# A change to a kernel

A Trainium2 kernel in raw Bass. Each change is traced through the code before it is run; then its result is given, and at the end why.

## The inputs

From the reference program:

~~~python
kernel_name = 'mk_adaln_d1_jaxref_r4_69b49a'
~~~

The reference program's inputs, by name, type and shape:

~~~text
L0_attn_out: float32 [4, 2048, 256]
L0_attn_Ww: float32 [256, 256]
L0_attn_Wr: float32 [256, 256]
L0_attn_decay: float32 [4]
L0_attn_log_alpha: float32 [4]
L0_ffn_w1_w: float32 [1024, 256]
L0_ffn_w1_s: float32 [1024]
L0_ffn_w2_w: float32 [1024, 256]
L0_ffn_w2_s: float32 [1024]
L0_ffn_h1_w: float32 [1024, 1024]
L0_ffn_h1_s: float32 [1024]
L0_ffn_h2_w: float32 [1024, 1024]
L0_ffn_h2_s: float32 [1024]
L0_ffn_w3_w: float32 [256, 1024]
L0_ffn_w3_s: float32 [256]
L0_c: float32 [4, 256]
L0_wmod: float32 [256, 1536]
~~~

## The kernel

This version passes the check below. Parts that the changes do not touch are left out, as marked.

~~~python
from contextlib import ExitStack
import numpy as np
import concourse.bass as bass
from concourse import mybir
F32 = mybir.dt.float32
F32R = mybir.dt.float32r
I32 = mybir.dt.int32
U16 = mybir.dt.uint16
ACT = mybir.ActivationFunctionType
ALU = mybir.AluOpType
AX = mybir.AxisListType
P = 128
B, T, D = 4, 2048, 256
H, DH, C = 4, 64, 64
HID = 1024
KT = D // P
HK = HID // P
NB = B // 2
NP = NB * (H // 2)
STEPS = T // C
TOK = NB * P
HB = C // 2
SB = 8
FS = SB - 1
FS_ROWS = {1: (7, 6), 2: (5, 4), 3: (3, 2, 1)}
# ... lines 26 to 31 stand in the diff
BLK_H2 = BLK_H1 + HK * HK
BLK_W3 = BLK_H2 + HK * HK
BLOCKS = BLK_W3 + HK * KT
SLOT = 8
SLOTS = BLOCKS // SLOT
UNIT_SLOTS = 2
CO_E, CO_DIST, CO_ID = 0, 1, 2
# ... lines 39 to 72 left out
def adaln_block(nc, x, wts, wv, wr, wmod, cT, scales, s3, decay, const, out):
    with ExitStack() as ctx:
        def sb(name, shape, dt=F32, c=ctx):
            return c.enter_context(nc.sbuf_tensor(name, [P] + list(shape), dt))
        def sem(name):
            return ctx.enter_context(nc.semaphore(name))
        def sems(name, n):
            return [sem(f"{name}{i}") for i in range(n)]
        main(nc, ctx, sb, sem, sems, x, wts, wv, wr, wmod, cT, scales, s3, decay, const, out)
def main(nc, ctx, sb, sem, sems, x, wts, wv, wr, wmod, cT, scales, s3, decay, const, out):
    pow_dram = nc.dram_tensor("decay_powers", (H, P), F32, kind="Internal").ap()
    duo = [ctx.enter_context(nc.psum_tensor(f"duo{i}", [P, 2, 512], F32)) for i in range(2)]
    solo = [ctx.enter_context(nc.psum_tensor(f"solo{i}", [P, 512], F32)) for i in range(2)]
    mlp = [ctx.enter_context(nc.psum_tensor(f"mlp{i}", [P, 512], F32)) for i in range(2)]
# ... lines 87 to 89 left out
    wv_sb = sb("wv_sb", [KT, D])
# ... lines 91 to 104 left out
    state = sb("state", [NP, 2, DH])
    rT = [sb(f"rT{i}", [NP, 2, C + 1]) for i in range(2)]
# ... lines 107 to 133 left out
    x_in, x_next = sem("x_in"), sem("x_next")
    decay_in, first_in, const_in, c_in, small_in = sem("decay_in"), sem("first_in"), sem("const_in"), sem("c_in"), sem("small_in")
    wmod_in, hi_in = sems("wmod_in", 2), sems("hi_in", SLOTS // UNIT_SLOTS)
    exp_ready, gamma_ready, pow_ready = sem("exp_ready"), sem("gamma_ready"), sem("pow_ready")
    pow_turned, pow_row, pow_out, pow_in, pow_full = sem("pow_turned"), sem("pow_row"), sem("pow_out"), sem("pow_in"), sem("pow_full")
    gate_done, gates_wide = sem("gate_done"), sem("gates_wide")
    rounded, checked, flag_col, flag_row, flag_set = sems("rounded", 2), sem("checked"), sem("flag_col"), sem("flag_row"), sem("flag_set")
    spread_done, mod_full, gates_spread, col_full = (sem(k) for k in (
        "spread_done", "mod_full", "gates_spread", "col_full"))
    shift_ready, gates_ready, cols_ready, near_tables, tables_ready, heads_ready, wr_ready = (sem(k) for k in (
        "shift_ready", "gates_ready", "cols_ready", "near_tables", "tables_ready", "heads_ready", "wr_ready"))
    pool_done, cleared, warm_set = sem("pool_done"), sem("cleared"), sem("warm_set")
    ident = con[:, CO_ID:CO_ID + P]
    st1 = sb("st1", [NB, 6])
    mv1 = sb("mv1", [NB, 2])
    ve1 = sb("ve1", [NB])
    rstd1 = sb("rstd1", [NB])
    h = sb("h", [NB, D])
    r = sb("r", [NB, D])
    ss = sb("ss", [NB * H])
# ... lines 154 to 166 stand in the diff
    sub_term = sb("sub_term", [2 * NP, SB])
    step_and_inv = sb("step_and_inv", [2, 2 * NP, HB])
    step_n, first_inv_t = (step_and_inv[:, i] for i in range(2))
    inv = sb("inv", [2 * NP, HB])
    diag = sb("diag", [2 * NP, C])
# ... lines 172 to 177 left out
    x1 = [sb(f"x1_{i}", [NB, D]) for i in range(2)]
# ... lines 179 to 182 left out
    xn2 = sb("xn2", [NB, D])
# ... lines 184 to 186 left out
    y = sb("y", [NB, D])
    unused = sb("unused", [1])
    w_full = sb("w_full", [SLOT, P])
    ln1_stats, ln1_mv, ln1_ve, ln1_rstd = sem("ln1_stats"), sem("ln1_mv"), sem("ln1_ve"), sem("ln1_rstd")
    h_mid, h_ready, sq_ready, ss_ready = sem("h_mid"), sem("h_ready"), sem("sq_ready"), sem("ss_ready")
    ss_floor, rinv_ready, r_ready, gah_ready, base_ready = (sem(k) for k in (
        "ss_floor", "rinv_ready", "r_ready", "gah_ready", "base_ready"))
# ... lines 194 to 199 stand in the diff
    low_ready, rows_ready, term_ready, sub_ready = sem("low_ready"), sem("rows_ready"), sem("term_ready"), sem("sub_ready")
    inv_ready, inv_t_ready, inv_moved, diag_ready = sem("inv_ready"), sem("inv_t_ready"), sem("inv_moved"), sem("diag_ready")
    step_full, step_ready, square_turned, square_ready = (sem(k) for k in (
        "step_full", "step_ready", "square_turned", "square_ready"))
    first_full, first_ready, rest_full = sem("first_full"), sem("first_ready"), sem("rest_full")
    mi_full, mi_ready, own_full, own_ready = sem("mi_full"), sem("mi_ready"), sem("own_full"), sem("own_ready")
    pred_full, inter_full, u_ready, vn_full, vn_ready, ds_full, state_ready = (sem(k) for k in (
        "pred_full", "inter_full", "u_ready", "vn_full", "vn_ready", "ds_full", "state_ready"))
    state_decayed = sem("state_decayed")
    o_state_ready, oT_ready, ao_full, ao_scaled, x1_ready = sem("o_state_ready"), sem("oT_ready"), sem("ao_full"), sem("ao_scaled"), sem("x1_ready")
    ln2_stats, ln2_mv, ln2_ve, ln2_rstd, xn2_ready = (sem(k) for k in (
        "ln2_stats", "ln2_mv", "ln2_ve", "ln2_rstd", "xn2_ready"))
    h2T_full, h2_ready, xh_ready, xl_ready = sem("h2T_full"), sem("h2_ready"), sem("xh_ready"), sem("xl_ready")
    l_full, l_act, l_ready = sems("l_full", 3), sems("l_act", 3), sems("l_ready", 3)
    prod_ready, l1_hi = sem("prod_ready"), sem("l1_hi")
    y_full, y_mid, y_ready = sems("y_full", NB), sems("y_mid", NB), sem("y_ready")
    y_out = sem("y_out")
    y_last = sems("y_last", NB)
    w_in = sem("w_in")
    y_half = sems("y_half", NB)
    layers = [(name, m, 0) for name in ("l1", "l2", "l3") for m in range(HK)]
    late = [("l3", m, 0) for m in range(HK)]
    def listed(first, columns, between):
        items = list(first)
# ... lines 224 to 246 stand in the diff
        ("intra", 0), ("fs", 0), ("fs", 1), ("fs", 2), ("fs", 3), ("expand", 0), ("far", 0), ("stats", 0, 1), ("check", 2), ("n", 1),
        ("warm", WARM_LINK), ("n", 2), ("warm", WARM_LINK), ("n", 3), ("heads", 1), ("warm", WARM_LINK), ("norm", 0, 1), ("round", 0), ("square", 0, 1), ("length", 0, 1),
        ("solve", 0), ("check", 3), ("unit", 0, 1), ("wr", 0), ("keys", 0), ("solve", 1), ("start", 0, 1), ("check", 4), ("round", 1), ("residual", 0), ("state", 0),
        ("gram", 1, 1), ("rg", 0, 1), ("intra", 0, 1), ("check", 5), ("fs", 0, 1), ("attn_out", 0), ("values", 0, 1), ("pred", 0, 1), ("warm_end", WARM_FLAG))]
    opening = [(*item, 0) for item in (
        ("norm2", 0), ("turn", 0), ("fs", 1), ("flag", 0), ("u", 0), ("flag", 1), ("ln2", 0), ("ln2", 1), ("parts", 0), ("residual", 0),
        ("round", 2), ("silu", 0))]
    second = listed([], layers[:2 * HK], {
        ("l1", 0): [("fs", 2, 0)],
        ("l1", 2): [("fs", 3, 0)],
        ("l1", 4): [("expand", 0, 0), ("far", 0, 0)],
        ("l1", 7): [("n", 1, 0), ("stats", 0, 1)],
        ("l2", 0): [("round", 3, 0), ("n", 2, 0), ("norm", 0, 1)],
# ... lines 260 to 265 left out
        ("l2", 7): [("round", 10, 0), ("values", 0, 1), ("norm2", 0, 1), ("gram", 0, 1), ("intra", 0, 1), ("residual", 0, 1)],
    })
    third = listed([], late + layers[:2 * HK], {
        ("l3", 0): [("round", 11, 0), ("fs", 0, 0)],
        ("l3", 1): [("round", 12, 0), ("pred", 0, 0), ("turn", 0, 0), ("u", 0, 0), ("fs", 1, 0)],
        ("l3", 2): [("round", 13, 0), ("fs", 2, 0)],
        ("l3", 3): [("fs", 3, 0)],
        ("l3", 4): [("ln2", 0, 0), ("expand", 0, 0), ("stats", 0, 1)],
        ("l3", 5): [("ln2", 1, 0)],
        ("l3", 6): [("n", 1, 0), ("far", 0, 0), ("norm", 0, 1), ("residual", 0, 1), ("square", 0, 1)],
        ("l3", 7): [("parts", 0, 0), ("silu", 0, 0), ("length", 0, 1), ("n", 2, 0), ("y", 0, 0), ("unit", 0, 1), ("y", 1, 0), ("n", 3, 0)],
        ("l1", 0): [("start", 0, 1)],
        ("l1", 2): [("gram", 0, 1), ("intra", 0, 1)],
# ... lines 279 to 288 stand in the diff
        return words.bitcast(U16).rearrange("p (n two) -> p two n", two=2)[:, 0, :]
    def walk(part, n, g, items):
        for name, k, ahead in items:
            a = n + ahead
            if isinstance(n, int):
                if (name, k, ahead) in late or name == "y":
                    happens = 2 <= n <= STEPS + 1
                elif name in ("l1", "l2", "norm2", "turn", "ln2", "parts", "silu"):
                    happens = 1 <= n <= STEPS
                else:
                    happens = a < STEPS
# ... lines 300 to 304 left out
    def begun(n, items):
        if items is mixed:
            return min(n + 2, STEPS) if isinstance(n, int) else n + 2
        return 3 if items is third else n + 1
# ... lines 309 to 311 left out
    def run(eng, step):
        step(1, 1, second)
        step(2, 0, third)
        passes = (STEPS - 5) // PASS
        with nc.Fori(0, passes, engines=(eng.engine,), hint_back_edge=True) as i:
            for j in range(PASS):
                step(PASS * i + 3 + j, (3 + j) % 2, mixed)
        for n in range(3 + PASS * passes, STEPS + 2):
            step(n, n % 2, mixed)
    def after(eng, semaphore, value):
        if not isinstance(value, int) or value > 0:
            eng.wait_ge(semaphore, value)
# ... lines 324 to 329 stand in the diff
        return y if second_one(a) else xin
    def h_of(a):
        return x1[1] if second_one(a) else h
    def turned_h(a):
        return mlp[0][:] if second_one(a) else duo[0][:, 0, :]
# ... lines 335 to 337 left out
        bank = mlp[e] if second_one(a) else duo[1][:, e, :]
        return bank[:, 0:NP * (C + 1)].rearrange("p (q n) -> p q n", n=C + 1)
    gated = [mlp[0], mlp[1], solo[0]]
    def nth(n, k):
        return HK * n - (HK - 1 - k)
# ... lines 343 to 350 left out
    unit = {key[:2]: u for u, key in enumerate(layers)} | {("y", b): 3 * HK + 2 * b for b in range(NB)}
    def units_done(m, u):
        return UNITS * m - (UNITS - 1 - u)
    def store_last(eng, c):
        for b in range(NB):
            eng.wait_ge(y_last[b], 1)
            eng.dma_start(tokens(out, c, STEPS - 1)[:, b:b + 1, :], y[half(c), b:b + 1, :]).then_inc(y_out, 16)
    with nc.Block() as block:
        @block.sync
        def _(sp):
# ... lines 361 to 364 left out
            def load_layers(m):
                for k in range(HK):
                    if k == 0:
                        after(sp, y_full[NB - 1], m - 1)
                    else:
                        sp.wait_ge(l_full[0], nth(m, k - 1))
                    load([(KT * i, w + KT * k, KT) for i, w in enumerate((BLK_W1, BLK_W2))])
                for k in range(HK):
                    if k == 0:
                        sp.wait_ge(l_full[0], nth(m, HK - 1))
                    else:
                        sp.wait_ge(l_full[1], nth(m, k - 1))
                    load([(0, BLK_H1 + HK * k, HK)])
            def load_late(m):
                for k in range(HK):
                    if k == 0:
                        sp.wait_ge(l_full[1], nth(m, HK - 1))
                    else:
                        sp.wait_ge(l_full[2], nth(m, k - 1))
                    load([(0, BLK_H2 + HK * k, HK)])
            def load_last(m):
                for k in range(NB):
                    if k == 0:
                        sp.wait_ge(l_full[2], nth(m, HK - 1))
# ... lines 389 to 393 left out
            def program(general):
                run(sp, lambda *args: step(general, *args))
# ... lines 396 to 401 left out
                sp.wait_ge(keys_in, 64 * (n + 1))
                for c in range(2):
                    sp.dma_start(last[C * c:C * c + 1], r[C * c + C - 1:C * c + C]).then_inc(last_in, 16)
            def move_inverse(a):
# ... lines 406 to 411 stand in the diff
            def attention(a, p):
                sp.wait_ge(base_ready, a + 1)
                if not isinstance(a, int) or a + 1 < STEPS:
                    load_tokens(a + 1)
                sp.wait_ge(r_ready, a + 1)
                keys(p)
# ... lines 418 to 429 stand in the diff
                        move_inverse(n + 1)
                    if not whole and n == STEPS + 1:
                        store_last(sp, 0)
                    else:
                        sp.wait_ge(y_ready, n - 1)
                        for c in range(2):
                            sp.dma_start(tokens(out, c, n - 2), y[half(c)]).then_inc(y_out, 16)
                if general and (whole or n <= STEPS):
# ... lines 438 to 443 stand in the diff
            sp.dma_start(con[:, CO_FIRST:CO_N], const[:, CO_FIRST:CO_N]).then_inc(const_in, 16)
            sp.wait_ge(wmod_in[1], 16)
            for i in range(SLOTS // UNIT_SLOTS):
                if i >= 2:
# ... lines 448 to 455 left out
                if i == 4:
                    sp.wait_ge(cleared, 1)
                    sp.wait_ge(r_ready, 1)
# ... lines 459 to 463 left out
            sp.wait_ge(r_ready, 2)
# ... lines 465 to 472 left out
            sp.wait_ge(y_out, 32 * (STEPS + 1))
        @block.gpsimd
        def _(pool):
            def rsqrt(dst, src, done):
                pool.tensor_tensor(dst[:], src[:], minus_half[:, 0:src.shape[1]], ALU.pow).then_inc(done, 1)
            def stats(a):
                pool.wait_ge(ln1_ve, a + 1)
                rsqrt(rstd1, ve1, ln1_rstd)
            def length(a):
# ... lines 482 to 487 left out
            def step(n, g, items):
                def part(name, k, a, p):
                    now = a + 1
                    if name == "round":
                        for u in ROUNDS_POOL.get(k, ()):
                            slot = slice(SLOT * u, SLOT * (u + 1))
                            pool.wait_ge(checked, u // UNIT_SLOTS + 1)
                            pool.tensor_copy(w_hi[:, slot, :], w_raw[:, slot, :]).then_inc(rounded[1], 1)
# ... lines 496 to 501 left out
                    if name == "residual":
                        if items is alone:
                            pool.wait_ge(gates_ready, NB)
                        if items is alone:
                            pool.wait_ge(r_ready, 2)
                        if items is opening:
                            pool.wait_ge(xl_ready, n)
                        pool.wait_ge(h_ready, now)
# ... lines 510 to 513 left out
                    if name == "rg":
                        if items is alone:
                            pool.wait_ge(heads_ready, 1)
                        pool.wait_ge(rT_ready, now)
                        pool.tensor_tensor(rg[:].rearrange("p (b q) c n -> p b (q c) n", b=NB),
                                           rT[p][:].rearrange("p (b q) c n -> p b (q c) n", b=NB)[:, :, :, 1:C + 1],
                                           head_decay[:].rearrange("p q c n -> p (q c) n").unsqueeze(1).to_broadcast([P, NB, H, C]),
                                           ALU.mult).then_inc(rg_ready, 1)
# ... lines 522 to 529 left out
                    if name == "l1":
                        pool.wait_ge(l1_hi, nth(n, k))
# ... lines 532 to 570 left out
        def _(act):
            def block_diagonal(a):
# ... lines 573 to 577 left out
                ins.then_inc(diag_ready, 1)
            def new_values(a):
                act.wait_ge(vn_full, a + 1)
                act.copy(vn[:].rearrange("p q e n -> p (q e n)"), solo[1][:]).then_inc(vn_ready, 1)
            def step(n, g, items):
                def part(name, k, a, p):
# ... lines 584 to 590 left out
                    if name == "round":
                        for u in ROUNDS_ACT.get(k, ()):
                            slot = slice(SLOT * u, SLOT * (u + 1))
                            act.wait_ge(checked, u // UNIT_SLOTS + 1)
                            act.copy(w_hi[:, slot, :], w_raw[:, slot, :]).then_inc(rounded[0], 1)
                    if name == "spread":
                        act.wait_ge(gate_done, 5)
                        act.copy(gate_cols[:].rearrange("p g k b n -> p (g k b) n"),
                                 gate_col[:].rearrange("p g k b -> p (g k b)").unsqueeze(2).to_broadcast([P, 2 * KT * B, C])).then_inc(gates_wide, 1)
                    if name == "gates":
                        for b in range(NB):
                            act.wait_ge(gates_spread, b + 1)
                            act.copy(mods[:, b, 2:4, :], mlp[b][:].rearrange("p (k d) -> p k d", k=2)).then_inc(gates_ready, 1)
                        act.wait_ge(cols_ready, 1)
# ... lines 605 to 611 stand in the diff
                    if name == "gram":
                        act.wait_ge(gram_full, now)
                        after(act, far_ready, a)
                        for e in range(2):
                            act.copy(gram[:, e], grams(a, e)[:, :, 0:C]).then_inc(gram_ready[e], 1)
                    if name == "n" and k == 3:
                        block_diagonal(a)
                    if name == "lead" or name == "solve" and k == 0:
                        act.wait_ge(own_full, now)
                        act.copy(vn[:].rearrange("p q e n -> p (q e n)"), solo[1][:]).then_inc(own_ready, 1)
                        act.wait_ge(mi_full, now)
                        act.activation(mi[:].rearrange("p k n -> p (k n)"), duo[0][:, 1, 2 * NP * HB:4 * NP * HB], ACT.Copy, scale=-1.0).then_inc(mi_ready, 1)
                    if name == "old":
                        act.wait_ge(inter_full, a)
                        act.copy(o_state[:].rearrange("p (b q) n -> p b (q n)", b=NB), duo[1][:, :, NP * DH:2 * NP * DH]).then_inc(o_state_ready, 1)
# ... lines 627 to 639 left out
                    if name == "l1":
                        act.wait_ge(l_full[0], nth(n, k))
                        if k >= 2:
                            act.wait_ge(prod_ready, nth(n, k - 2))
                        act.activation(gate[k % 2][:], gated[k % 3][:, 0:TOK], ACT.Silu,
                                       scale=scale_sb[:, 0, k:k + 1]).then_inc(l_act[0], 1)
                        for j in ([k - 1] if k > 0 else []) + ([k] if k == HK - 1 else []):
                            act.wait_ge(prod_ready, nth(n, j))
                            act.copy(act_hi[0][:, j, :], full[j % 3][:]).then_inc(l1_hi, 1)
                    if name in ("l2", "l3"):
                        layer, m = (1 if name == "l2" else 2), of_step(name, k, n)
                        act.wait_ge(l_full[layer], nth(m, k))
                        if k >= 2:
                            act.wait_ge(l_ready[layer], nth(m, k - 2))
                        else:
                            act.wait_ge(l_ready[layer - 1], nth(m, HK - 2 + k))
                        s = scale_sb[:, layer + 1, k:k + 1]
                        act.activation(full[k % 2][:], mlp[k % 2][:, 0:TOK], ACT.Gelu, scale=s)
                        act.activation(act_hi[layer % 2][:, k, :], mlp[k % 2][:, 0:TOK], ACT.Gelu, scale=s).then_inc(l_act[layer], 1)
                walk(part, n, g, items)
            act.dma_start(cT_sb[:], cT).then_inc(c_in, 16)
            act.dma_start(wmod_sb[:, :, 0:2 * D], wmod[:, :, 0:2 * D]).then_inc(wmod_in[0], 16)
# ... lines 662 to 665 left out
            act.dma_start(wmod_sb[:, :, 2 * D:6 * D], wmod[:, :, 2 * D:6 * D]).then_inc(wmod_in[1], 16)
# ... lines 667 to 672 left out
            act.activation(ca1[:, 1, :], duo[1][:, 1, D:2 * D], ACT.Identity, bias=1.0).then_inc(shift_ready, 1)
# ... lines 674 to 681 left out
        def _(dve):
# ... lines 683 to 693 left out
            def norm(name, nxt):
                a = nxt - 1
                if name == "stats":
                    if second_one(a):
                        dve.wait_ge(x_next, 32)
                    else:
                        dve.wait_ge(x_in, 32 * nxt - 32 if not isinstance(a, int) or a > 1 else 32)
                    norm_stats(x_of(a), st1, mv1, ve1, nxt, ln1_stats, ln1_mv, ln1_ve)
                if name == "norm":
# ... lines 703 to 705 left out
                    h_a, x_a = h_of(a), x_of(a)
# ... lines 707 to 712 left out
                    ins.then_inc(h_ready, 1)
                if name == "square":
                    dve.wait_ge(h_ready, nxt)
# ... lines 716 to 721 left out
                if name == "unit":
                    dve.wait_ge(rinv_ready, nxt)
                    dve.tensor_tensor(r[:].rearrange("p b (h d) -> p (b h) d", h=H), h_of(a)[:].rearrange("p b (h d) -> p (b h) d", h=H),
                                      rinv[:].unsqueeze(2).to_broadcast([P, NB * H, DH]), ALU.mult).then_inc(r_ready, 1)
# ... lines 726 to 737 left out
            def step(n, g, items):
                def low_part(layer, k):
                    dve.tensor_tensor(act_lo[layer % 2][:, k, :], full[k % 2][:], act_hi[layer % 2][:, k, :].bitcast(F32),
                                      ALU.subtract).then_inc(l_ready[layer], 1)
                def part(name, k, a, p):
# ... lines 743 to 754 left out
                            a = NPAIR + H + hp
                            ins = dve.tensor_scalar(wr_turned[:, hp, :], wr_turned[:, hp, :], gam[:, a:a + 1], None, ALU.mult)
                        ins.then_inc(wr_ready, 1)
                    if name == "start":
                        dve.wait_ge(rT_full, now)
# ... lines 760 to 765 stand in the diff
                        dve.tensor_tensor(by_head, by_head,
                                          tail_decay[:].unsqueeze(1).unsqueeze(3).to_broadcast([P, NB, H, DH]), ALU.mult).then_inc(kg_ready, 1)
                    if name == "intra":
                        if items is alone:
                            dve.wait_ge(tables_ready, 1)
                        dve.wait_ge(gram_ready[1], now)
                        for e in range(2):
                            ins = dve.tensor_tensor(intra[p][:, e], grams(a, e)[:, :, 1:C + 1], intra_mask[:, e].rearrange("p b q n -> p (b q) n"), ALU.mult)
                        ins.then_inc(intra_ready, 1)
                    if name == "u":
                        dve.wait_ge(v_ready, now)
                        dve.wait_ge(pred_full, a)
                        by_head = v[p][:].rearrange("p b (q e d) -> p e (b q) d", e=2, d=DH)
                        dve.tensor_tensor(by_head, by_head, duo[0][:, :, 0:NP * DH].rearrange("p e (q d) -> p e q d", q=NP), ALU.subtract).then_inc(u_ready, 1)
                    if name == "fs" and k == 0:
                        dve.wait_ge(near_ready, now)
                        dve.tensor_reduce(low[:], near[:].rearrange("p e q (a n) -> p (e q) n a", n=SB), AX.X, ALU.add).then_inc(low_ready, 1)
                        dve.tensor_copy(sub[:], con[:, CO_EYE:CO_EYE + SB].unsqueeze(1).to_broadcast([P, 2 * NP, SB])).then_inc(sub_ready, 1)
                    if name == "fs" and k > 0:
                        rows, at = {}, 0
# ... lines 786 to 816 left out
                    if name == "state":
# ... lines 818 to 822 left out
                        if items is alone:
                            dve.tensor_copy(o, outputs).then_inc(oT_ready, 1)
                            dve.tensor_copy(s, change).then_inc(state_ready, 1)
                        else:
# ... lines 827 to 829 left out
                            dve.tensor_tensor(s, s, change, ALU.add).then_inc(state_ready, 1)
                    if name == "attn_out":
# ... lines 832 to 834 left out
                        dve.tensor_tensor(xo[:], duo[1][:, 0, :].rearrange("p (b n) -> p b n", b=NB),
                                          ga, ALU.mult).then_inc(ao_scaled, 1)
                        dve.wait_ge(ao_scaled, now)
# ... lines 838 to 852 left out
                    if name == "l1":
                        dve.wait_ge(l_act[0], nth(n, k))
                        if k >= 3:
                            dve.wait_ge(l_ready[0], nth(n, k - 3))
                        up, s = gated[k % 3][:, TOK:2 * TOK], scale_sb[:, 1, k:k + 1]
                        dve.scalar_tensor_tensor(full[k % 3][:], up, s, gate[k % 2][:], ALU.mult, ALU.mult).then_inc(prod_ready, 1)
                    if name in ("l2", "l3"):
                        layer, m = (1 if name == "l2" else 2), of_step(name, k, n)
                        dve.wait_ge(l_act[layer], nth(m, k))
                        low_part(layer, k)
                    if name == "y":
# ... lines 864 to 867 left out
                        dve.tensor_tensor(y[:, k, :], mlp[k][:, 0:D], gbs[:, k, :], ALU.mult).then_inc(y_mid[k], 1)
# ... lines 869 to 930 left out
            dve.tensor_copy(pow_row_sb[0:H, :], solo[1][0:H, 0:P]).then_inc(pow_row, 1)
# ... lines 932 to 934 left out
            dve.tensor_scalar(ca1[:, 0, :], duo[1][:, 0, D:2 * D], 1.0, None, ALU.add).then_inc(shift_ready, 1)
# ... lines 936 to 945 left out
        def _(pe):
# ... lines 947 to 961 left out
            def old_state(b, hp, c, e):
                q, col = b * (H // 2) + hp, NP * DH + (2 * hp + c) * C
                return pe.matmul(duo[1][half(1 - e), b, col:col + C], state[half(e), q, c, :], rg[half(e), q, c, :], start=True, stop=True)
            def corner(m, e, q, c):
                return pe.matmul(solo[1][quarter(c, 1), q * P + DH * e:q * P + DH * e + DH], mi[quarter(c, 0), m, :],
# ... lines 967 to 970 left out
            def step(general, n, g, items):
                def weights_in(m, u):
                    pe.wait_ge(w_in, 32 * units_done(m, u))
                def product(dst, w, parts, is_first, is_last):
                    for i, part in enumerate(parts):
# ... lines 976 to 982 stand in the diff
                        if k == 2:
                            pe.wait_ge(v_ready, begun(n, items))
                        if k == 0:
                            if items is second:
                                pe.wait_ge(rounded[1], 4)
# ... lines 988 to 992 left out
                        if k >= 3:
                            pe.wait_ge(prod_ready, nth(n, k - 3))
                        if general:
                            weights_in(n, unit[name, k])
                        for i, w in enumerate((BLK_W1, BLK_W2)):
                            for j in range(KT):
                                mm = product(bank[:, i * TOK:(i + 1) * TOK], (w_hi[:, w + KT * k + j, :], w_full[:, KT * i + j, :]),
                                             (xh[:, j, :], xl[:, j, :]), j == 0, j == KT - 1)
                        mm.then_inc(l_full[0], 1)
                    if name in ("l2", "l3"):
# ... lines 1003 to 1028 stand in the diff
                    rows = slice(k * P, (k + 1) * P)
                    if k == 0 and js[0] == 0:
                        pe.wait_ge(l_act[2], nth(m, HK - 2))
                        if items is third:
                            pe.wait_ge(rounded[1], 9)
                    if k == 1 and js[0] == 0:
                        pe.wait_ge(l_act[2], nth(m, HK - 1))
                    for j in js:
                        if first_time:
                            pe.wait_ge(l_ready[2], nth(m, j))
                        u, first = unit["y", k] + j // (HK // 2), KT * (j % (HK // 2))
                        if general and first == 0:
                            weights_in(m, u)
                        w3 = w_hi[:, BLK_W3 + KT * j:BLK_W3 + KT * (j + 1), :].rearrange("p a n -> p (a n)")
                        w3_full = w_full[:, first:first + KT, :].rearrange("p a n -> p (a n)")
                        for i, part in enumerate((hi, lo)):
                            ops = (part[:, j, rows].bitcast(F32), w3_full) if general else (part[:, j, rows], w3)
                            mm = pe.matmul(mlp[k][:, 0:D], *ops, start=j == 0 and i == 0, stop=j == HK - 1 and i == 1)
                        if general and j == HK // 2 - 1:
                            mm.then_inc(y_half[k], 1)
                    if js[-1] == HK - 1:
# ... lines 1050 to 1057 stand in the diff
                        last_layer(0, True, range(HK - 1))
                    if name == "y" and k == 1 and not general:
                        last_layer(1, False, range(HK // 2))
                        last_layer(0, True, range(HK - 1, HK))
                        last_layer(1, False, range(HK // 2, HK))
                    if name == "gates":
                        pe.wait_ge(cols_ready, 1)
                        pe.wait_ge(gates_wide, 1)
                        for b in range(NB):
                            for i in range(2 * KT):
                                mm = pe.transpose(mlp[b][:, i * P:(i + 1) * P], gate_cols[:, i // KT, i % KT, 2 * b:2 * b + 2, :].rearrange("p b n -> p (b n)"), ident)
                            mm.then_inc(gates_spread, 1)
# ... lines 1070 to 1073 left out
                    if name == "flag" and k == 0:
                        pe.wait_ge(flag_col, 1)
                        pe.transpose(duo[1][0:1, 1, 0:P], any_low[:], ident).then_inc(flag_row, 1)
                    if name == "ready":
                        pe.wait_ge(small_in, 5 * 16)
                    if name == "tables":
# ... lines 1080 to 1082 left out
                        pe.matmul(solo[0][:, 0:H * C], con[:, CO_TURN:CO_TURN + P], flat, start=True, stop=True).then_inc(pow_full, 1)
                    if name == "heads" and k == 0:
                        flat = hank[:].rearrange("p h n -> p (h n)")
                        pe.matmul(solo[1][:, 0:H * C], con[:, CO_ROW:CO_ROW + P], flat, start=True, stop=True).then_inc(pow_full, 1)
                    if name == "start":
                        pe.wait_ge(h_ready, now)
                        if second_one(a):
                            pe.wait_ge(gates_ready, NB)
                        else:
                            after(pe, state_ready, a if items is second else a - 1)
# ... lines 1093 to 1099 stand in the diff
                            mm = pe.transpose(in_r[:, q * P:(q + 1) * P], r[:, b, hp * P:(hp + 1) * P], ident)
                        mm.then_inc(rT_full, 1)
# ... lines 1102 to 1116 stand in the diff
                        pe.wait_ge(rT_ready, now)
                        if second_one(a):
                            pe.wait_ge(hT_ready, now)
                        if items is second:
                            pe.wait_ge(ao_scaled, a)
                        for q, c, e in blocks:
                            mm = pe.matmul(grams(a, e)[half(c), q, :], rT[p][half(e), q, c, 0:C], rT[p][half(e), q, c, :], start=True, stop=True)
# ... lines 1124 to 1131 stand in the diff
                            mm = pe.matmul(duo[0][half(c), e, q * DH:(q + 1) * DH], rT[p][half(e), q, c, 0:C],
                                           state[half(e), q, c, :], start=True, stop=True)
                        mm.then_inc(pred_full, 1)
                    if name == "n":
                        pe.wait_ge(const_in, 16)
                        if k == 1:
                            pe.wait_ge(cross_ready, now)
                            pe.wait_ge(inv_ready, now)
                            if items is third:
                                pe.wait_ge(state_ready, a)
                        if k == 2:
                            pe.wait_ge(step_ready, now)
                            pe.wait_ge(inv_t_ready, now)
                            if items is third:
                                pe.wait_ge(ao_scaled, a)
# ... lines 1147 to 1149 left out
                        for m in range(2 * NP) if k == 1 else ():
                            for c in range(2):
                                mm = first_term(m, c, c)
                        for e, q, c, i in quarters if k > 1 else ():
                            rows, m = quarter(c, i), e * NP + q
                            if k == 2:
                                mm = square_and_term(m, rows)
                            if k == 3:
                                back = quarter(1 - c if items is mixed else c, i)
                                mm = pe.matmul(of_head(duo[1][back, 1, 0:2 * NP * HB])[:, m, :], square_t[rows, m, :], first_two[rows, m, :], start=True, stop=True)
                        mm.then_inc({1: step_full, 2: first_full, 3: rest_full}[k], 1)
# ... lines 1161 to 1180 left out
                    if name == "lead" or name == "solve" and k == 0:
# ... lines 1182 to 1187 left out
                        pe.wait_ge(diag_ready, now)
# ... lines 1189 to 1191 left out
                        else:
                            pe.wait_ge(rg_ready, a)
# ... lines 1194 to 1211 left out
                    if name == "solve" and k == 1:
# ... lines 1213 to 1215 left out
                        for e, q, c, i in quarters:
                            if i == 0:
                                mm = corner(e * NP + q, e, q, c)
                        mm.then_inc(vn_full, 1)
                    if name == "state":
# ... lines 1221 to 1225 left out
                        for q, c, e in blocks:
                            mm = pe.matmul(duo[0][half(e), c, NP * C + q * DH:NP * C + (q + 1) * DH], kg[p][half(c), q, e, :],
                                           vn[half(c), q, e, :], start=True, stop=True)
                        mm.then_inc(ds_full, 1)
                    if name == "attn_out":
# ... lines 1231 to 1233 left out
                        for b in range(NB):
                            for hp in range(H // 2):
                                mm = pe.matmul(duo[1][:, 0, b * D:(b + 1) * D], o_state[:, b * (H // 2) + hp, :], wr_turned[:, hp, :],
                                               start=hp == 0, stop=hp == H // 2 - 1)
                        mm.then_inc(ao_full, 1)
                    if name == "turn":
# ... lines 1240 to 1242 left out
                        for kt in range(KT):
                            for b in range(NB):
                                mm = pe.transpose(solo[1][:, (kt * NB + b) * P:(kt * NB + b + 1) * P], xn2[:, b, kt * P:(kt + 1) * P], ident)
                        mm.then_inc(h2T_full, 1)
                walk(part, n, g, items)
            def shift(b):
                for k in range(KT):
                    mm = pe.matmul(duo[1][:, b, :], scB[:, k, 2 * b:2 * b + 2, :].rearrange("p b n -> p (b n)"), wmod_sb[:, k, 0:2 * D],
# ... lines 1251 to 1262 left out
            for q, col in enumerate([c * D + k * P for c in (3, 4, 2, 5) for k in range(KT)]):
                for k in range(KT):
                    mm = pe.matmul(mlp[0][:, B * q:B * q + B], wmod_sb[:, k, col:col + P], scT[:, k, :], start=k == 0, stop=k == KT - 1)
# ... lines 1266 to 1306 left out
~~~

## The check

Each version is built for the chip and then run in the instruction-level simulator with its race detector on. The run must end, and the outputs must be finite and agree with the reference within bounds. A version can fail by a data race, a semaphore race, a deadlock, NaN or inf, wrong values, a read of memory that it has not written, or a refusal by the build. The simulator fills memory that was never written with NaN and refuses most reads of bytes that still belong to an earlier tile. The race detector takes semaphore waits and drains, with what follows from them, as order. Queue order serves between TensorE's matmuls and transposes, except in the row-tile case below; on another engine it does not order a compute instruction's write after an earlier compute instruction's read, whatever the distance. It also counts as data races, when nothing orders them, two engines on one PSUM bank and 32-partition quadrant, reads included; two matmuls from different row tiles of one tiling mode into one bank and quadrant; and two Pool instructions in which different Q7 cores both read or both write the same 16 partitions, the cores being counted from each operand's start partition. A wait on an engine's compute instruction covers its earlier compute instructions. Most reads of SBUF or PSUM bytes last written under another tensor's name are refused, padding included.

## Change 1, to the kernel above

~~~diff
--- before.py
+++ after.py
@@ -26,6 +26,10 @@
 FS_PARTS = len(FS_ROWS)
 MASKS = 3
 PASS = 12
+BETWEEN = 3
+SQ = 32
+SQS = P // SQ
+MOVES = 16 * SQS * SQS
 EPS = 1e-5
 BLK_W1, BLK_W2 = 0, HK * KT
 BLK_H1 = BLK_W2 + HK * KT
@@ -154,13 +158,14 @@
     ssm = sb("ssm", [NB * H])
     rinv = sb("rinv", [NB * H])
     base = [sb(f"base{i}", [NB, D]) for i in range(2)]
-    hT = sb("hT", [KT, NB, P])
+    hT = sb("hT", [NB, KT, P])
     v = [sb(f"v{i}", [NB, D]) for i in range(2)]
     kg = [sb(f"kg{i}", [NP, 2, DH]) for i in range(2)]
     gram = sb("gram", [2, NP, C])
     intra = [sb(f"intra{i}", [2, NP, C]) for i in range(2)]
     rg = sb("rg", [NP, 2, C])
     near, cross, far = (sb(k, [2, NP, C]) for k in ("near", "cross", "far"))
+    h_blocks, r_blocks = (t[:].rearrange("p e q n -> p (e q n)") for t in (near, cross))
     low = sb("low", [2 * NP, SB])
     sub = sb("sub", [2 * NP, SB])
     sub_rows = sb("sub_rows", [2 * NP * 2 * SB])
@@ -194,6 +199,7 @@
     hT_full, hT_ready, rT_full, rT_ready = (sem(k) for k in ("hT_full", "hT_ready", "rT_full", "rT_ready"))
     v_full, v_ready, kg_ready = sem("v_full"), sem("v_ready"), sem("kg_ready")
     keys_in, last_in = sem("keys_in"), sem("last_in")
+    h_turned, r_turned, hT_in, rT_in = sem("h_turned"), sem("r_turned"), sem("hT_in"), sem("rT_in")
     gram_full, intra_ready, rg_ready = sem("gram_full"), sem("intra_ready"), sem("rg_ready")
     gram_ready, silu_loaded = sems("gram_ready", 2), sem("silu_loaded")
     near_ready, cross_ready, far_ready = sem("near_ready"), sem("cross_ready"), sem("far_ready")
@@ -224,23 +230,21 @@
         for item in columns:
             items += [item] + between.get(item[:2], [])
         return items
-    mixed = listed([("rg", 0, 0), ("start", 0, 1)], late + layers[:2 * HK], {
-        ("l3", 0): [("norm2", 0, 0)],
-        ("l3", 1): [("values", 0, 1), ("pred", 0, 0), ("gram", 0, 1), ("turn", 0, 0), ("intra", 0, 1), ("u", 0, 0)],
-        ("l3", 2): [("fs", 0, 1)],
-        ("l3", 3): [("fs", 1, 1)],
-        ("l3", 4): [("fs", 2, 1)],
-        ("l3", 5): [("ln2", 0, 0), ("fs", 3, 1)],
-        ("l3", 6): [("ln2", 1, 0), ("expand", 0, 1)],
+    mixed = listed([("rg", 0, 0), ("norm2", 0, 0)], late + layers[:2 * HK], {
+        ("l3", 1): [("values", 0, 1), ("pred", 0, 0), ("gram", 0, 1), ("turn", 0, 0), ("intra", 0, 1), ("u", 0, 0), ("fs", 0, 1)],
+        ("l3", 2): [("fs", 1, 1), ("residual", 0, 1)],
+        ("l3", 3): [("fs", 2, 1)],
+        ("l3", 4): [("fs", 3, 1)],
+        ("l3", 5): [("ln2", 0, 0), ("expand", 0, 1)],
+        ("l3", 6): [("ln2", 1, 0)],
         ("l3", 7): [("parts", 0, 0), ("silu", 0, 0), ("y", 0, 0), ("y", 1, 0)],
-        ("l1", 7): [("lead", 0, 0), ("far", 0, 1), ("stats", 0, 2)],
-        ("l2", 0): [("old", 0, 0), ("norm", 0, 2)],
+        ("l1", 7): [("stats", 0, 2), ("lead", 0, 0), ("far", 0, 1)],
+        ("l2", 0): [("old", 0, 0), ("norm", 0, 2), ("flip", 0, 2)],
         ("l2", 1): [("keys", 0, 0)],
         ("l2", 2): [("join", 0, 0), ("square", 0, 2)],
         ("l2", 3): [("length", 0, 2)],
-        ("l2", 4): [("n", 3, 1), ("state", 0, 0)],
-        ("l2", 5): [("unit", 0, 2)],
-        ("l2", 6): [("attn_out", 0, 0), ("residual", 0, 2)],
+        ("l2", 4): [("n", 3, 1), ("unit", 0, 2), ("state", 0, 0), ("flip", 1, 2)],
+        ("l2", 6): [("attn_out", 0, 0)],
     })
     alone = [(*item, 0) if len(item) == 2 else item for item in (
         ("check", 0), ("ready", 0), ("start", 0), ("spread", 0), ("tables", 0), ("gram", 0), ("heads", 0), ("check", 1), ("values", 0), ("gates", 0), ("warm", WARM_CHAIN),
@@ -279,10 +283,10 @@
         ("l1", 7): [("solve", 0, 0), ("fs", 0, 1), ("fs", 1, 1)],
         ("l2", 0): [("old", 0, 0), ("values", 0, 1), ("keys", 0, 0), ("fs", 2, 1)],
         ("l2", 1): [("solve", 1, 0), ("fs", 3, 1), ("expand", 0, 1), ("stats", 0, 2)],
-        ("l2", 2): [("state", 0, 0), ("norm", 0, 2)],
+        ("l2", 2): [("state", 0, 0), ("norm", 0, 2), ("flip", 0, 2)],
         ("l2", 3): [("far", 0, 1), ("n", 1, 1), ("square", 0, 2)],
-        ("l2", 4): [("length", 0, 2), ("attn_out", 0, 0), ("residual", 0, 2)],
-        ("l2", 5): [("n", 2, 1), ("unit", 0, 2)],
+        ("l2", 4): [("length", 0, 2), ("attn_out", 0, 0)],
+        ("l2", 5): [("n", 2, 1), ("unit", 0, 2), ("flip", 1, 2)],
         ("l2", 7): [("n", 3, 1)],
     })
     def low_halves(words):
@@ -324,6 +328,8 @@
     def tokens(dram, c, t):
         rows = slice(t * C, (t + 1) * C) if isinstance(t, int) else bass.ds(t * C, C)
         return dram[c::2, rows, :].rearrange("b p d -> p b d")
+    def moved(a):
+        return not isinstance(a, int) or a > 3
     def second_one(a):
         return isinstance(a, int) and a == 1
     def x_of(a):
@@ -406,6 +412,22 @@
                 sp.wait_ge(inv_t_ready, a + 1)
                 for c in range(2):
                     sp.dma_start(first_inv_t[half(1 - c)], square_t[half(c)]).then_inc(inv_moved, 16)
+            def move_blocks(a, p):
+                sp.wait_ge(v_full, a)
+                sp.wait_ge(h_turned, a - 3)
+                blocks_of = h_blocks.rearrange("p (q c n) -> p q c n", q=NP, n=SQ)
+                for i in range(SQS):
+                    for c in range(SQS):
+                        to = hT[SQ * c:SQ * c + SQ].rearrange("p b k n -> p (b k) n")
+                        sp.dma_start(to[:, :, SQ * i:SQ * i + SQ], blocks_of[SQ * i:SQ * i + SQ, :, c, :]).then_inc(hT_in, 16)
+                sp.wait_ge(pred_full, a - 2)
+                sp.wait_ge(rg_ready, a - 2)
+                sp.wait_ge(r_turned, a - 3)
+                blocks_of = r_blocks.rearrange("p (q c n) -> p q c n", q=NP, n=SQ)
+                for i in range(SQS):
+                    at = 1 + SQ * (i % 2)
+                    for c in range(SQS):
+                        sp.dma_start(rT[p][SQ * c:SQ * c + SQ, :, i // 2, at:at + SQ], blocks_of[SQ * i:SQ * i + SQ, :, c, :]).then_inc(rT_in, 16)
             def load_tokens(t):
                 for c in range(2):
                     sp.dma_start(xin[half(c)], tokens(x, c, t)).then_inc(x_in, 16)
@@ -418,12 +440,12 @@
                 last_token(a)
             def step(general, n, g, items):
                 whole = not isinstance(n, int)
-                if items is mixed and (whole or n + 1 < STEPS):
-                    attention(n + 1, 1 - g)
                 if whole or 2 <= n <= STEPS + 1:
                     if general:
                         load_late(n - 1)
                         load_last(n - 1)
+                    if items is mixed and (whole or n + 1 < STEPS):
+                        attention(n + 1, 1 - g)
                     if items is third:
                         attention(n + 1, 1 - g)
                     if items is mixed and (whole or n + 1 < STEPS):
@@ -438,6 +460,8 @@
                     load_layers(n)
                 if items is second:
                     attention(n + 1, 1 - g)
+                if items in (third, mixed) and (whole or n + 2 < STEPS):
+                    move_blocks(n + 2, g)
             sp.dma_start(dec[:], decay).then_inc(decay_in, 16)
             sp.dma_start(con[:, 0:CO_FIRST], const[:, 0:CO_FIRST]).then_inc(first_in, 16)
             load_tokens(0)
@@ -605,7 +629,7 @@
                         act.wait_ge(small_in, 5 * 16)
                     if name == "start":
                         act.wait_ge(hT_full, now)
-                        act.copy(hT[:].rearrange("p k b n -> p (k b n)"), turned_h(a)).then_inc(hT_ready, 1)
+                        act.copy(hT[:].rearrange("p b k n -> p (b k n)"), turned_h(a)).then_inc(hT_ready, 1)
                     if name == "values":
                         act.wait_ge(v_full, now)
                         act.copy(v[p][:].rearrange("p b n -> p (b n)"), solo[0][:]).then_inc(v_ready, 1)
@@ -760,6 +784,14 @@
                         rT_cols, before = (rT[i][:].rearrange("p q c n -> p (q c) n") for i in (p, 1 - p))
                         dve.tensor_copy(rT_cols[:, :, 0:1], before[:, :, C:C + 1])
                         dve.tensor_copy(rT_cols[:, :, 1:C + 1], turned_r(a).rearrange("p (q n) -> p q n", n=C)).then_inc(rT_ready, 1)
+                    if name == "flip" and k == 0:
+                        dve.wait_ge(h_ready, now)
+                        dve.transpose(h_blocks, h[:].rearrange("p b d -> p (b d)")).then_inc(h_turned, 1)
+                    if name == "flip" and k == 1:
+                        dve.wait_ge(r_ready, now)
+                        dve.transpose(r_blocks, r[:].rearrange("p b d -> p (b d)")).then_inc(r_turned, 1)
+                        rT_cols, before = (rT[i][:].rearrange("p q c n -> p (q c) n") for i in (p, 1 - p))
+                        dve.tensor_copy(rT_cols[:, :, 0:1], before[:, :, C:C + 1]).then_inc(rT_ready, 1)
                     if name == "keys":
                         dve.wait_ge(keys_in, 64 * now)
                         by_head = kg[p][:].rearrange("p (b q) e d -> p b (q e) d", b=NB)
@@ -976,7 +1008,7 @@
                         general_ops = (w[1], part.bitcast(F32)) if general else (w[0], part)
                         mm = pe.matmul(dst, *general_ops, start=is_first and i == 0, stop=is_last and i == 1)
                     return mm
-                def layer(name, k):
+                def layer(name, k, js=range(HK)):
                     bank = gated[k % 3] if name == "l1" else mlp[k % 2]
                     m = of_step(name, k, n)
                     if name == "l1":
@@ -1003,26 +1035,28 @@
                         i = 1 if name == "l2" else 2
                         hi, lo = act_hi[(i - 1) % 2], act_lo[(i - 1) % 2]
                         w = (BLK_H1 if i == 1 else BLK_H2) + HK * k
-                        if k < 2:
-                            pe.wait_ge(prod_ready if i == 1 else l_act[i - 1], nth(m, HK - 2 + k))
-                        if k >= 2:
-                            pe.wait_ge(l_act[i], nth(m, k - 2))
-                        if general:
-                            weights_in(m, unit[name, k])
-                        if items is mixed and name == "l2" and k == 2 and (not isinstance(n, int) or n + 1 < STEPS):
-                            pe.wait_ge(inv_moved, 32 * n - 64)
-                        if items is second:
-                            pe.wait_ge(rounded[0], k + 1)
-                        if i == 2 and isinstance(n, int) and n == 2:
-                            if k < 5:
-                                pe.wait_ge(rounded[0], 9 + k)
-                            else:
-                                pe.wait_ge(rounded[1], k)
-                        for j in range(HK):
+                        if js[0] == 0:
+                            if k < 2:
+                                pe.wait_ge(prod_ready if i == 1 else l_act[i - 1], nth(m, HK - 2 + k))
+                            if k >= 2:
+                                pe.wait_ge(l_act[i], nth(m, k - 2))
+                            if general:
+                                weights_in(m, unit[name, k])
+                            if items is mixed and name == "l2" and k == 2 and (not isinstance(n, int) or n + 1 < STEPS):
+                                pe.wait_ge(inv_moved, 32 * n - 64)
+                            if items is second:
+                                pe.wait_ge(rounded[0], k + 1)
+                            if i == 2 and isinstance(n, int) and n == 2:
+                                if k < 5:
+                                    pe.wait_ge(rounded[0], 9 + k)
+                                else:
+                                    pe.wait_ge(rounded[1], k)
+                        for j in js:
                             if k == 0:
                                 pe.wait_ge(l_ready[i - 1], nth(m, j))
                             mm = product(bank[:, 0:TOK], (w_hi[:, w + j, :], w_full[:, j, :]), (hi[:, j, :], lo[:, j, :]), j == 0, j == HK - 1)
-                        mm.then_inc(l_full[i], 1)
+                        if js[-1] == HK - 1:
+                            mm.then_inc(l_full[i], 1)
                 def last_layer(k, first_time, js):
                     m = n - 1
                     hi, lo = act_hi[0], act_lo[0]
@@ -1050,8 +1084,15 @@
                         mm.then_inc(y_full[k], 1)
                 def part(name, k, a, p):
                     now = a + 1
-                    if name in ("l1", "l2", "l3"):
+                    paired = name == "l3" and k < 2 and items is mixed and not general
+                    if name in ("l1", "l2", "l3") and not paired:
                         layer(name, k)
+                    if paired and k == 0:
+                        layer("l3", 0, range(HK - 1))
+                    if paired and k == 1:
+                        layer("l3", 1, range(BETWEEN))
+                        layer("l3", 0, range(HK - 1, HK))
+                        layer("l3", 1, range(BETWEEN, HK))
                     if name == "y" and general:
                         last_layer(k, k == 0, range(HK))
                     if name == "y" and k == 0 and not general:
@@ -1093,7 +1134,7 @@
                         h_a, in_h, in_r = h_of(a), turned_h(a), turned_r(a)
                         for kt in range(KT):
                             for b in range(NB):
-                                mm = pe.transpose(in_h[:, (kt * NB + b) * P:(kt * NB + b + 1) * P], h_a[:, b, kt * P:(kt + 1) * P], ident)
+                                mm = pe.transpose(in_h[:, (b * KT + kt) * P:(b * KT + kt + 1) * P], h_a[:, b, kt * P:(kt + 1) * P], ident)
                         mm.then_inc(hT_full, 1)
                         pe.wait_ge(r_ready, now)
                         for q, (b, hp) in enumerate(pair_of):
@@ -1102,15 +1143,21 @@
                     if name == "values":
                         if items is alone:
                             pe.wait_ge(tables_ready, 1)
-                        pe.wait_ge(hT_ready, now)
+                        if items is not mixed:
+                            pe.wait_ge(hT_ready, now)
                         if items in (second, third):
                             pe.wait_ge(prod_ready, nth(n, HK - 3))
                         if items is mixed:
+                            pe.wait_ge(hT_in, MOVES * n - 2 * MOVES)
+                            pe.wait_ge(rT_in, MOVES * n - 2 * MOVES)
                             pe.wait_ge(rT_ready, n + 1)
+                            pe.wait_ge(rT_ready, now)
                             pe.wait_ge(prod_ready, nth(n - 1, HK - 3))
+                            pe.wait_ge(ao_scaled, n)
+                            pe.wait_ge(state_ready, n)
                         for b in range(NB):
                             for kt in range(KT):
-                                mm = pe.matmul(solo[0][:, b * D:(b + 1) * D], hT[:, kt, b, :], wv_sb[:, kt, :], start=kt == 0, stop=kt == KT - 1)
+                                mm = pe.matmul(solo[0][:, b * D:(b + 1) * D], hT[:, b, kt, :], wv_sb[:, kt, :], start=kt == 0, stop=kt == KT - 1)
                         mm.then_inc(v_full, 1)
                     if name == "gram":
                         pe.wait_ge(const_in, 16)
@@ -1124,8 +1171,12 @@
                         mm.then_inc(gram_full, 1)
                     if name == "pred":
                         pe.wait_ge(const_in, 16)
-                        pe.wait_ge(hT_ready, now if items is alone else begun(n, items))
-                        pe.wait_ge(rT_ready, now if items is alone else begun(n, items))
+                        if items is mixed and isinstance(n, int):
+                            pe.wait_ge(ao_scaled, n)
+                            pe.wait_ge(state_ready, n)
+                        if items is not mixed:
+                            pe.wait_ge(hT_ready, now if items is alone else begun(n, items))
+                            pe.wait_ge(rT_ready, now if items is alone else begun(n, items))
                         if items is alone:
                             pe.wait_ge(state_ready, a)
                         for q, c, e in blocks:
~~~

### Trace

1. Hunks in order.
- Constants: `BETWEEN = 3`, `SQ = 32`, `SQS = 4`, `MOVES = 16*4*4 = 256`.
- `hT` becomes `[NB, KT, P]`, the same bytes. `h_blocks` and `r_blocks` are 512-column views of `near` and `cross`.
- Four new semaphores: `h_turned`, `r_turned`, `hT_in`, `rT_in`.
- `mixed` loses `start`, gains `flip` 0 and 1 two steps ahead, and takes `residual` one step ahead. `fs`, `expand`, `norm2` and `unit` move.
- `third` gains both flips and loses its second residual.
- `moved` is defined with no printed use.
- SP gains `move_blocks`, and `attention` moves behind the late weight loads.
- ACT's hT copy follows the new layout.
- DVE gains two transposes and the column-0 copy into `rT[p]`.
- PE: `layer` takes `js`, l3 0 and l3 1 interleave, the transposes write (b k) order, and `values` and `pred` have new waits.

2. Is the block arithmetic right? A 32x32 block transpose leaves, at partition 32i+s and column 128q+32c+n, the value `h[32i+n]` at column 128q+32c+s. The DMA puts it in `hT` at partition 32c+s, block q, column 32i+n, with q = b*2+k. That is `hT[d, b, k, token]`, as `hT[:, b, kt, :]` reads it. For rT, token block i goes to half `i // 2` and columns `1 + 32*(i % 2)`, so i=3 fills 33..64 of half 1. Both DMA sides are [32, 4, 32], with partitions only in dim 0. The Trainium skill's VectorE page says that the DVE transposes 32x32 blocks independently into SBUF, as this needs. Values agree.

3. Do the counts meet? `third` at n=2 flips a=4, so `h_turned` is 1, and `move_blocks(4, 0)` waits `a - 3` = 1. It waits `v_full` 4, which is values(3) in `third`. At n=3 `values` takes a=4 and waits 256*3-512 = 256, exactly 16 DMAs of 16. A middle trip, n=15: a=16 waits 3328 = 13 sets, moves 4..16. At the end, n=29 moves a=31 (n+2 < 32) and n=30 waits 256*28, for 28 moves. `rT_ready` has 4 from `start` for a=0..3, then flip a=4 makes 5 = `now`. Every count is reached.

4. Can increments of two steps meet one wait? Moves of a start after `v_full` a, and from a=5 on values(a-1) had waited for both `hT_in` and `rT_in` before that increment. Each wait asks for its complete set, which respects the DMA page's warning about partial counts. No mixture is possible.

5. Is the rT slot free? Moves of a=n+2 overwrite the slot of a=n. `pred_full` and `rg_ready` at `a - 2` = n: `u` waits `pred_full, a` and PE waits `rg_ready, a`, so index 0 has neither and value n means index n. gram(n) is earlier on PE. DVE's column-64 read of that slot happened in flip(n+1), or at n=2 in `start` of a=3, before the `r_turned` value awaited. The DVE column-0 write has its own path: `u` waited for pred(n), and `state` follows PE's lead, which waited for rg(n). The printed PE lines for `state` end in `ds_full`; DVE's wait on it lies in left-out lines.

6. DVE reads `before` column 64 of a=n+1, which a DMA wrote. Does anything order that? `intra` in the same step waits `gram_ready[1]`, after PE's `rT_in` wait. Pool's `rg` of a=n waits only `rT_ready`; however, in step n-1 Pool's `l1` waits `l1_hi`, which follows `l_full[0]`, and PE issued that after the `rT_in` wait in `values`. Both are ordered.

7. `near` and `cross` as scratch. The writer of the next `near` and `cross` is in left-out lines, but it works from gram, and PE waits for both DMA semaphores before gram, so the DMA reads are over. Flip 0 in `mixed` stands at l2 0; the read of `near` in `fs` 0 stands at l3 1 and carries `low_ready`. Flip 1 follows `state`, and PE has n 3 before its state. In `third`, flip 1 stands before n 3, but n 3 reads `square_t` and `first_two`, not `cross`. The wait that closes n 1 and n 2 on DVE is in left-out lines.

8. h and r overwritten. norm(n+2) writes `h`; residual(n+1) now runs late, at l3 2. SP waits `base_ready` before `load_tokens`, and `stats` waits `x_in`, so Pool's read of h precedes norm. The DVE transpose of the older h is ordered through `h_turned`, `hT_in` and gram. For `r`, the wait on the `last` DMA is left out; `unit` moves ahead of `state` and l2 5. The removed PE reads take their waits with them.

9. Does removing `hT_ready` from PE lose an order on ACT? ACT's `block_diagonal` at n 3, step n-1, may read duo[1], which gram overwrites. PE's l3 0 waits `l_act[1]` nth(n-1, 6), which ACT issues at l2 6, after l2 4. l3 0 precedes `values` and gram, so those ACT reads are covered. For duo[0], the `state_ready, n` wait covers the DVE reads of the state change. `ao_scaled, n` covers duo[1] bank 0. solo[0] keeps its `prod_ready` wait.

10. The split of l3. k=0 runs j 0..6, then k=1 runs j 0..2, then k=0 j=7, then the rest of k=1. The banks are mlp[0] and mlp[1], so the two open groups share none. k=1 begins after `l_act[1]` nth(m, 7). j=7 waits `l_ready[1]` 8 of that step, which needs only ACT and DVE of l2 7. The increment falls at `js[-1] == 7`, once per k. The js=[7] call skips only a prelude already run.

11. Can SP hang? In the general pass: late loads, attention(n+1), inverse, stores, load_layers(n), moves. attention waits for residual at l3 2, which needs none of SP's later work. load_layers ends on l2 6, by which time l2 7's weights are issued. The moves need flip 1, queued at l2 4. DVE reaches it without the moves, since they serve nothing before step n+1. `base_ready` has no gap: `third` gives 3, n=3 gives 4.

12. Tail: at n=31 `values` is absent, so `pred` has its own `ao_scaled` and `state_ready` waits for integer n. rT of a=31 was awaited at n=30.

13. No fault follows from the printed lines. The riskiest access is the DMA refill of `rT[p]` from `cross`, closed by `pred_full`, `rg_ready`, `r_turned` before it and `rT_in` in `values` after it. The remaining risk sits in left-out waits on `cross` and `r`. The forecast is a pass.

Verdict before the run: it passes the check (chance of passing: 77 in 100).

### Result

The version failed with a data race.

~~~text
PsumBankConflict: PSUM bank conflict (core 0): PE WRITE(duo1) and the earlier Activation READ(duo1) both use PSUM bank 3, partitions 64-95, and nothing orders them: the earlier instruction is Activation instruction #175 and engine PE is only synchronized with Activation instructions through #173.
Prior Instruction I-5230 : ACT Activation out=[dt.float32@diag_set+32:[[512, 128], [64, 8], [1, 32]]] in=[dt.float32@duo1_set+512:[[1024, 128], [1, 256]], 0, dt.float32@con_set+335:[[688, 128], [1, 1]], 0] func=ActivationFunctionType.Copy  update:S[diag_ready]++1
Current Instruction I-29211 :  PE Matmult out=[dt.float32@duo1_set+66048:[[1024, 64], [1, 65]]] in=[dt.float32@rT0_set+33345:[[520, 64], [1, 65]], dt.float32@rT0_set+33345:[[520, 64], [1, 64]]] start_tensor_calc=True stop_tensor_calc=True tile_size=(64, 64) tile_position=(64, 64) 
~~~

## Trying a fix

The message sets the matmul of `gram`, with `rT0` and therefore an even `a`, against the copy carrying `diag_ready`, Activation #175. Both use bank 3, partitions 64-95. PE is synchronized only through #173. In `third`, `("n", 3, 1)` stands behind `("l2", 7)`, so at n=2 ACT issues `block_diagonal(3)` after its last GELU. At n=3 PE reaches `gram(4)` behind `l_act[1]` waits that end at that GELU. Before the change, `pred` waited `hT_ready` at `begun(n, items)`, an ACT copy issued after the diagonal. Removing the `hT_ready` waits of `values` and `pred` for `mixed` set the fault off. Step n has to wait for `diag_ready` n + 1, index n. Placed in `values`, the wait precedes `pred` and `gram`. In later steps the diagonal stands at `l2` 4 and is already covered.

~~~diff
--- before.py
+++ after.py
@@ -1153,4 +1153,5 @@
                             pe.wait_ge(rT_ready, n + 1)
                             pe.wait_ge(rT_ready, now)
+                            pe.wait_ge(diag_ready, n + 1)
                             pe.wait_ge(prod_ready, nth(n - 1, HK - 3))
                             pe.wait_ge(ao_scaled, n)
~~~

At n=3 the wait asks for 4, which `block_diagonal(3)` supplies after indices 0 to 2. Every later step adds one, and `lead` asks for the same value later in the step. ACT can finish that diagonal from PE work issued in the previous step, so no cycle should arise. The remaining risk is a second order that rested on the removed waits or on left-out readers of `cross`, `near` or `r`. A pass is somewhat likelier than a failure. Chance of passing: 70 in 100.

The patched version passed the check.

The pass confirms that the wait closes the reported conflict and that its count is reached; the patched version was not run on a chip. It cures the fault. At n=3 it also holds `values` and `pred` behind the diagonal, an overlap that a wait at the head of `gram` would keep. "Every later step adds one" is false at the tail: steps 31 to 33 add none, and `values` is absent there too.

## Why change 1 failed

The rule is in the Trainium skill's PSUM page: two engines must not meet on one bank and quadrant, and collisions there return wrong data. Before the change, `values` already waited for `hT_ready` 5 at n=3, ahead of the same wait in `pred`. The ACT copy of `start` that set it was queued behind the read. A chip is exposed too; whether its timing would let them meet was not run.

The trace in hindsight. Step 9 asked the right question and closed it with the wrong schedule: "which ACT issues at l2 6, after l2 4". That placement, `("l2", 4): [("n", 3, 1), ...`, belongs to `mixed`. For n=3 the step before is `third`, whose last printed line is `("l2", 7): [("n", 3, 1)],`. Walking `third` into n=3 once would have shown this before the run.

The next `l_act` wait, `l_act[i], nth(m, k - 2)` at l3 2, comes after `gram` and could not help.

Step 9 also checked the removed `hT_ready` only against a middle trip, although `begun(n, items)` gives 5 at n=3 and named the lost order. Step 13 then found no fault in the printed lines and left the remaining risk to unseen waits on `cross` and `r`. The read inside `block_diagonal` is left out, but step 9 had named it, and the schedules and waits that leave it uncovered are printed.

To carry over. When a change drops a wait on another engine's semaphore, list every access of that engine, in SBUF or PSUM, that the wait covered. Check each at the seam between differently ordered schedules as well as in the steady loop.
